# A change to a kernel

A Trainium2 kernel in raw Bass. Each change is traced through the code before it is run; then its result is given, and at the end why.

## The inputs

The reference program's inputs, by name, type and shape:

~~~text
x: float32 [6250, 128]
src: int32 [200000]
dst: int32 [200000]
edge_weight: float32 [200000]
L0_gnn_weight: float32 [3, 128, 128]
L0_gnn_w_ih: float32 [384, 128]
L0_gnn_w_hh: float32 [384, 128]
L0_gnn_b_ih: float32 [384]
L0_gnn_b_hh: float32 [384]
L1_gnn_W0: float32 [128, 128]
L1_gnn_b0: float32 [128]
L1_gnn_W1: float32 [128, 128]
L1_gnn_b1: float32 [128]
L1_gnn_W2: float32 [128, 128]
L1_gnn_b2: float32 [128]
~~~

## The kernel

This version passes the check below. Parts that the changes do not touch are left out, as marked.

~~~python
from contextlib import ExitStack
import concourse.bass as bass
from concourse import mybir
F32 = mybir.dt.float32
I32 = mybir.dt.int32
I16 = mybir.dt.int16
F16 = mybir.dt.float16
BF16 = mybir.dt.bfloat16
ALU = mybir.AluOpType
ACT = mybir.ActivationFunctionType
P = 128
N_NODES = 6250
# ... lines 13 to 28 left out
SUB = GW // 4
PARTS = GW // SUB
# ... lines 31 to 34 left out
SLAB_TILES = [(0, 13), (13, 25), (25, 37), (37, 49)]
SLABS = len(SLAB_TILES)
SHORT = SLAB_TILES[-1][1] - SLAB_TILES[-1][0]
assert all(h1 - h0 == SHORT for h0, h1 in SLAB_TILES[1:])
PIECES = 2
SH = 13
RUN_SPANS = 4
RUN = 224
RUN_BASE = N_EDGES - P * RUN
RUN_BUFS = 16
STORE = 4
STORES = RUN // STORE
STORE_TURNS = RUN_BUFS // STORE
assert STORES % STORE_TURNS == 0 and STORES * STORE == RUN
NO_SUM = P * RUN
# ... lines 50 to 55 left out
WIN = 2
# ... lines 57 to 59 left out
LANES = SPAN_PAIRS
GATHERS = NODES // WIN // LANES
WINDOWS = GATHERS * LANES
FOREIGN = P
LEAP = 336
REACH = 416
LEAPS = -(-N_EDGES // LEAP)
LAST_LEAP = (N_EDGES - REACH) // LEAP
assert LAST_LEAP * LEAP + REACH == N_EDGES and REACH >= LEAP + SHARE
AHEAD_SPANS = 4
# ... lines 70 to 82 stand in the diff
UNIT = BATCH
UNIT_WINDOWS = [(0, 5), (5, 10), (10, 14)]
UNIT_BANKS = [0, 2, 5]
UNITS = len(UNIT_WINDOWS)
# ... lines 87 to 92 stand in the diff
RZ_GATES_AT, IH_GATES_AT = 1, 2
FIRST_BATCH = 1
TURNS = {12: [(0, 4), (1, 7)], 13: [(2, 4)], 14: [(3, 4), (4, 7)], 15: [(5, 4), (6, 7)], 16: [(7, 7)], 17: [(8, 7)],
         18: [(9, 7)], 19: [(10, 7)], 20: [(11, 7)], 22: [(12, 7)]}
X_KEPT_AT = 23
PAIRS = GROUPS // 2
# ... lines 99 to 109 left out
def gnn_program(nc, x, src, dst, firsts, nodes, edges, edge_weight, gnn_w, w_ih, w_hh, b_ih, b_hh,
                W0, b0, W1, b1, W2, b2, out):
    ctx = ExitStack()
    with ctx:
# ... lines 114 to 122 left out
        sum_rows = nc.dram_tensor("sum_rows", [P * RUN + 1, P], F32).ap()
# ... lines 124 to 126 left out
        def group_slab(g, s):
            h0, h1 = SLAB_TILES[s]
            rows = adj_w[0:SIZE].rearrange("(g e) -> g e", e=PARTS * P * ROW)[bass.ds(g, 1), P * PARTS * SUB * h0:P * PARTS * SUB * h1]
            return rows.rearrange("o (p e) -> (o p) e", p=P)
        def strip_pieces(g, u):
            rows = adj_w[0:SIZE].rearrange("(g e) -> g e", e=PARTS * P * ROW)[bass.ds(g, 1), :]
            first = P * PARTS * SUB * SLAB_TILES[0][1]
            return (rows[:, 0:first].rearrange("o (s p u e) -> u (o p) s e", s=1, p=P, u=PARTS)[u],
                    rows[:, first:].rearrange("o (s p u e) -> u (o p) s e", s=SLABS - 1, p=P, u=PARTS)[u])
# ... lines 136 to 154 left out
        assert 23 * P <= ROW
        wT = sb("wT", [P, 9, P])
        run_bufs = sb("run_bufs", [P, RUN_BUFS, P])
        run_edges = sb("run_edges", [P, RUN, 3])
# ... lines 159 to 194 left out
        run_from = sb("run_from", [LANES, WIN, RUN_SPANS])
        run_last = sb("run_last", [LANES, WIN, RUN_SPANS])
        run_lane = sb("run_lane", [LANES, WIN, RUN_SPANS])
        run_mask = sb("run_mask", [LANES, WIN, RUN_SPANS])
        run_ends = sb("run_ends", [LANES, 2, WIN, RUN_SPANS], I32)
# ... lines 200 to 286 left out
        s_leap = sem("s_leap")
        s_index = sem("s_index")
        s_near = [sem(f"s_near{b}") for b in range(2)]
        s_steps = sem("s_steps")
# ... lines 291 to 312 left out
        s_bmm = sem("s_bmm")
        s_bev = sem("s_bev")
# ... lines 315 to 321 left out
        s_place = sem("s_place")
        s_none = sem("s_none")
# ... lines 324 to 327 left out
        s_stored = [sem(f"s_stored{b}") for b in range(STORE_TURNS)]
        s_ends = [sem(f"s_ends{i}") for i in range(RUN_SPANS)]
        s_last = sem("s_last")
# ... lines 331 to 341 left out
        s_mark_pool = sem("s_mark_pool")
        s_mark_pe = sem("s_mark_pe")
# ... lines 344 to 346 left out
        N_IN = 15
        N_CONST = 19
        AHEAD = 2
        KEY_STEPS = 6
        INDEX_STEPS = 3
# ... lines 352 to 361 stand in the diff
        START = 1
        FREE = 2
        SC = 8
        SC_FIRST = 11
        STAT = 2 * PT + 2
# ... lines 367 to 371 left out
        EARLY = len([j for j, (c, n) in enumerate(CHUNKS) if (c + n) * P <= DENSE * GW])
        MASK_STEPS = 5
        PLACE_STEPS = 10 + WIN * RUN_SPANS
# ... lines 375 to 393 left out
        widths = [ROWS * LANES, 2 * (2 + WPARTS) * LANES, 4 * SLOTS, 2 * 3 * SLOTS, 2 * REACH // 2, BUFS * BATCH * P // 2,
                  BUFS * BATCH * KINDS * WIDE // 2, FUSED_TILES * SPAN]
        starts_at = [sum(widths[:i]) for i in range(len(widths) + 1)]
        assert starts_at[-1] <= NODES + 6 * GW
# ... lines 398 to 400 left out
        columns = columns.bitcast(BF16).rearrange("p (b n k w t) -> p b n k w t", b=2, n=BATCHES, k=2 + WPARTS, t=2)
        edges_now = edges_now[0:LANES, :].rearrange("p (b e k) -> p b e k", b=2, k=3)
        near = near[0:LANES, :].bitcast(I16).rearrange("p (b e) -> p b e", b=2)
        hot_lo = hot_lo.bitcast(BF16).rearrange("p (b w x) -> p b w x", b=BUFS, w=BATCH)
        hot = hot.bitcast(BF16).rearrange("p (b k w x) -> p b k w x", b=BUFS, w=BATCH, k=KINDS)
        run_low = late[:, 0:RUN]
        run_nodes = run_bufs[:, 0:2, :].rearrange("p b f -> p (b f)")[:, 0:RUN]
# ... lines 408 to 410 left out
        def end_buf(span, d, part):
            return 2 * (WIN * span + d) + part
        assert end_buf(RUN_SPANS, 0, 0) <= RUN_BUFS and starts_at[-1] + P // 2 <= NODES + 6 * GW
        def sums_kept(b):
            return sum_rows[0:P * RUN, :].rearrange("(p e) f -> p e f", e=RUN)[:, STORE * b:STORE * (b + 1), :]
        def sums_made(b):
            return run_bufs[:, b % STORE_TURNS * STORE:(b % STORE_TURNS + 1) * STORE, :]
        def stored_by(turn, q):
            by_sp = [len(range(q, STORES, STORE_TURNS)), len(range(q, STORES - LAST_STORES, STORE_TURNS))]
            return 16 * sum(by_sp[min(t, 1)] for t in range(turn))
# ... lines 421 to 426 left out
        def hot_before(t, k=0):
            return BATCHES * sum(map(hot_steps, range(t))) + k * hot_steps(t)
        def evicted(t, k=0):
            return UNITS * (EV + BATCHES * sum(map(evictions, range(t))) + k * evictions(t))
        def column_steps(t):
            return COL_STEPS if has_weights(t) else 2
        def columns_before(t):
            return sum(map(column_steps, range(t)))
        def gates_at(t):
# ... lines 436 to 445 stand in the diff
            v = columns[:, par, k, kind, :, :].rearrange("p w (o t) -> p w o t", o=1)
            return v.to_broadcast([P, BATCH, width // 2, 2])
        def every_window(iota, width):
            return iota[:, :].rearrange("p (o x t) -> p o x t", o=1, t=2).to_broadcast([P, BATCH, width // 2, 2])
        def stage(i, dt=F32):
# ... lines 451 to 474 left out
        def res_tile(t, n=1):
            return shared[:, bass.ds(t * P, n * P)]
        def group(t, g):
            return t[:, bass.ds(g * GW, GW)]
# ... lines 479 to 482 left out
        def _(sp):
# ... lines 484 to 492 left out
            sp.dma_start(sum_rows[NO_SUM:NO_SUM + 1, 0:P - 1], zeros).then_inc(s_none, 16)
            sp.dma_start(sum_rows[NO_SUM:NO_SUM + 1, P - 1:P], zeros[:, 0:1]).then_inc(s_none, 16)
            sp.wait_ge(s_wsrc, 2 * 16 * WIN)
            sp.wait_ge(s_pad, 1)
            sp.dma_start(run_edges[:, :, :].rearrange("p e k -> p (e k)").bitcast(I32),
                         edges[RUN_BASE:N_EDGES, :].rearrange("(p e) k -> p (e k)", e=RUN)).then_inc(s_list, 16)
            sp.dma_start(Y[:, 0:FULL, :], x[0:FULL * P, :].rearrange("(t p) f -> p t f", p=P)).then_inc(s_xin, 16)
            sp.dma_start(Y[0:TAIL, FULL, :], x[FULL * P:N_NODES, :]).then_inc(s_xin, 16)
            def layer_streams(adj, first, layers):
                with sp.Fori(0, layers) as l:
                    with sp.Fori(0, GROUPS) as g:
                        n = (first + l) * GROUPS + g
                        for s, (h0, h1) in enumerate(SLAB_TILES):
                            sp.wait_ge(s_used, SLABS * n + s + 1)
                            sp.dma_start(slab(s).rearrange("p u h c -> p u (h c)"),
                                         strips(adj)[:, bass.ds(PARTS * g, PARTS), h0 * SUB:h1 * SUB])\
                              .then_inc(s_slab[s], 16)
            def dense_slab(layer, g, s):
                sp.wait_ge(s_used, SLABS * (layer * DENSE + g) + s + 1)
                sp.dma_start(slab(s).rearrange("p u h c -> p (u h c)"), group_slab(g, s)).then_inc(s_slab[s], 16)
            def store_sums(turn, b):
                sp.wait_ge(s_acc, RUN * turn + STORE * (b + 1))
                sp.dma_start(sums_kept(b), sums_made(b)).then_inc(s_stored[b % STORE_TURNS], 16)
            def sums_due(slab_used):
                return [b for b in range(STORES - LAST_STORES) if max(PACE_FIRST + PACE_SLABS * STORE * (b + 1) // PACE, 0) == slab_used]
            def dense_streams(layer, first=0):
                for g in range(first, DENSE):
                    for s in range(SLABS):
                        dense_slab(layer, g, s)
                        if g or layer:
                            for b in sums_due(SLABS * (g - 1 if g else DENSE - 1) + s):
                                store_sums(1 + (layer if g else layer - 1), b)
# ... lines 525 to 528 left out
            def store_strips(t):
                span = ORDER[t]
                group, par = divmod(span, 2)
                for b in range(STRIPS_PER_GATHER):
                    done = BATCHES * t + STRIP_BATCHES * (b + 1)
                    for n in range(done - STRIP_BATCHES, done):
                        for i in rounds_at(n - STORE_LAG):
                            if i % STORE == STORE - 1:
                                store_sums(0, i // STORE)
                    sp.wait_ge(s_bev, evicted(t, STRIP_BATCHES * (b + 1)))
                    sp.dma_start(strip_rows(adj_h)[STRIPS_PER_GATHER * span + b:STRIPS_PER_GATHER * span + b + 1, :, :]
                                 .rearrange("o p e -> (o p) e"),
                                 strip_h[:, b, :, :].rearrange("p h c -> p (h c)")).then_inc(s_sh[b], 16)
                    if has_weights(t):
                        column = strip_w[:, 1 - par, b, :, :]
                        first, later = strip_pieces(group, STRIPS_PER_GATHER * par + b)
                        sp.dma_start(first, column[:, 0:SH, :].rearrange("p (s h) c -> p s (h c)", s=1))\
# ... lines 546 to 550 left out
            def spans_done():
# ... lines 552 to 555 left out
                sp.wait_ge(s_bmm, UNITS * (BUFS + BATCHES * GATHERS))
# ... lines 557 to 566 left out
            with sp.If(fits):
# ... lines 568 to 582 left out
                def stream_counts(l, i, r, s):
                    h0, h1 = HALF_TILES[s]
                    sp.wait_ge(s_used_h, HALVES * (GROUPS * l + 2 * i + r) + s + 1)
                    sp.dma_start(counts_slab(r, s)[:, :, 0:h1 - h0, :].rearrange("p u h c -> p u (h c)"),
                                 strips(adj_h)[:, bass.ds(2 * PARTS * i + PARTS * r, PARTS), h0 * SUB:h1 * SUB])\
# ... lines 588 to 594 left out
                for use, (s, r) in enumerate((s, r) for s in range(HALVES) for r in range(2)):
# ... lines 596 to 610 left out
                for c, (k0, k1) in enumerate(OUT_CHUNKS):
# ... lines 612 to 617 left out
            with sp.Else():
# ... lines 619 to 626 left out
                with sp.Fori(0, BLOCKS) as b:
                    block_edges = bass.ds(b * EB, EB)
                    sp.wait_ge(s_bv, START + BV * b)
                    cols = [(src_c, src), (dst_c, dst)]
                    for k, (t, a) in enumerate(cols):
                        sp.dma_start(t[:, :], a[block_edges].rearrange("(p o) -> p o", o=1)).then_inc(s_ld[k], 16)
                    for k, (t, a) in enumerate(((src_r, src), (dst_r, dst), (w_r, edge_weight))):
# ... lines 634 to 640 left out
                for j, (c, n) in enumerate(CHUNKS):
# ... lines 642 to 649 left out
        def _(pool):
            pool.iota(bases[:, :, 0:RUN_SPANS], pattern=[[1, WIN], [SPAN, RUN_SPANS]], base=FIRST_RUN * SPAN,
# ... lines 652 to 674 left out
            pool.iota(bases[:, :, RUN_SPANS:GATHERS], pattern=[[1, WIN], [SPAN, FIRST_RUN]], base=0,
# ... lines 676 to 678 left out
            pool.iota(own_i[:, :, 0:RUN_SPANS], pattern=[[1, WIN], [SPAN, RUN_SPANS]], base=FIRST_RUN * SPAN,
                      channel_multiplier=WIN).then_inc(s_const, 1)
            pool.iota(own_i[:, :, RUN_SPANS:GATHERS], pattern=[[1, WIN], [SPAN, FIRST_RUN]], base=0,
                      channel_multiplier=WIN).then_inc(s_const, 1)
            pool.iota(lane_firsts, pattern=[[RUN, P - 1]], base=RUN, channel_multiplier=0,
# ... lines 684 to 686 left out
            def add_own(t, par):
                pool.tensor_copy(stage(weights_now), weights_of(par)).then_inc(s_own, 1)
                for to, own in ((key_now, own_key), (lo_now, own_lo)):
                    slots = stage(to).rearrange("p (d e) -> p d e", e=SHARE)[:, :, OWN:SHARE]
                    pool.tensor_copy(slots, own[:, :, bass.ds(t, 1)]).then_inc(s_own, 1)
            def near_rows(g, buf, fetch=False):
                made = [0]
                def index_step(ins):
                    made[0] += 1
                    ins.then_inc(s_index, 1)
                    pool.wait_ge(s_index, INDEX_STEPS * g + made[0])
                    pool.sem_inc(s_mark_pool, 1)
                pool.wait_ge(s_leap, g + 1)
                pool.sem_inc(s_mark_pool, 1)
                index_step(pool.tensor_scalar(leap_f[:, :], n_leaps[:, :], -1.0, float(LAST_LEAP), ALU.add, ALU.min))
                index_step(pool.tensor_scalar(leap_i[:, buf:buf + 1], leap_f[:, :], 0.0, float(LEAP), ALU.max, ALU.mult))
                if fetch:
                    gather_near(buf)
                index_step(pool.tensor_scalar(leap_start[:, buf:buf + 1], leap_f[:, :], 0.0, float(LEAP), ALU.max, ALU.mult))
                assert made[0] == INDEX_STEPS
            def gather_near(buf):
                pool.indirect_dma_start(out=near[:, buf, :], out_offset=None,
                                        in_=nodes.rearrange("(e o) -> e o", o=1),
                                        in_offset=bass.IndirectOffsetOnAxis(ap=leap_i[:, buf:buf + 1], axis=0))\
                    .then_inc(s_near[buf], 16)
            def take_places(g, buf):
                pool.wait_ge(s_steps, WIN * (g + 1))
                pool.sem_inc(s_mark_pool, 1)
# ... lines 715 to 718 left out
                pool.tensor_scalar(take_now[:, :], steps_in[:, :], leap_start[:, buf:buf + 1], float(N_EDGES - OWN),
                                   ALU.add, ALU.min).then_inc(s_take, 1)
                pool.wait_ge(s_take, g + 1)
                pool.sem_inc(s_mark_pool, 1)
            def gather(par, d):
                pool.indirect_dma_start(out=edges_now[:, par, d * SHARE:d * SHARE + OWN, :].bitcast(I32)
# ... lines 725 to 731 stand in the diff
                    ins.then_inc(s_colv, 1)
                    pool.wait_ge(s_colv, columns_before(t) + made[0])
                    pool.sem_inc(s_mark_pool, 1)
                pool.wait_ge(s_cola, t + 1)
                pool.sem_inc(s_mark_pool, 1)
                def batches(kind):
# ... lines 738 to 743 stand in the diff
                    col_step(pool.tensor_copy(part, rest.to_broadcast([P, BATCHES, BATCH, 2])))
                    if p < WPARTS - 1:
                        col_step(pool.tensor_tensor(rest, rest, part[:, :, :, 0:1], ALU.subtract))
                assert made[0] == column_steps(t)
            for par in range(2):
                pool.memset(edges_now[:, par, :, :], 0.0).then_inc(s_zero_hot, 1)
            pool.wait_ge(s_zero_hot, 2)
            for g in range(2):
                near_rows(g, g, fetch=True)
            take_places(0, 0)
            for d in range(WIN):
                gather(0, d)
            near_rows(2, 0, fetch=True)
            pool.wait_ge(s_wsrc, 16 * WIN)
            pool.sem_inc(s_mark_pool, 1)
            take_places(1, 1)
            for d in range(WIN):
                gather(1, d)
            def fetch_round(turn, i):
                if i >= RUN_BUFS:
                    if i % STORE == 0:
                        use, q = divmod(i // STORE - STORE_TURNS, STORE_TURNS)
                        pool.wait_ge(s_stored[q], stored_by(turn, q) + 16 * (use + 1))
                    pool.wait_ge(s_acc, RUN * turn + i - RUN_BUFS + 2)
# ... lines 768 to 825 stand in the diff
            for buf in range(2):
                pool.wait_ge(s_near[buf], 16 * ((GATHERS + 4 - buf) // 2))
            def fetch_rows(layer):
                pool.wait_ge(s_rows, 2 * 16 * (layer + 1))
                if layer:
                    pool.wait_ge(s_flipr, (GROUPS - DENSE) * layer)
                else:
                    pool.wait_ge(s_fagg, GATE_ORDER.index(GATHERS - 1) + 1)
                for i in range(RUN):
                    if i and i % PACE == 0:
                        used = PACE_FIRST + PACE_SLABS * (i // PACE)
                        pool.wait_ge(s_used, SLABS * (1 + DENSE * layer) + used)
                    fetch_round(1 + layer, i)
            pool.wait_ge(s_flag, 1)
            fits = pool.value_load(flag[0:1, 0:1], min_val=0, max_val=1)
            with pool.If(fits):
# ... lines 842 to 848 stand in the diff
                    pool.wait_ge(s_bv, START + BV * (b + 1))
                    pool.sem_inc(s_mark_pool, 1)
                    for adj, val, s in ((adj_w, w_sum, s_scw), (adj_c, count, s_scc)):
                        pool.indirect_dma_start(out=adj.rearrange("(e o) -> e o", o=1),
                                                out_offset=bass.IndirectOffsetOnAxis(ap=cell[:, 0:1], axis=0),
                                                in_=val[:, :], in_offset=None, compute_op=ALU.add).then_inc(s, 16)
                    pool.wait_ge(s_scw, 16 * (b + 1))
                    pool.wait_ge(s_scc, 16 * (b + 1))
                    pool.sem_inc(s_scattered, 1)
        @block.tensor
        def _(pe):
            pe.sem_inc(s_used, SLABS)
            pe.sem_inc(s_used_h, 2 * HALVES)
            pe.sem_inc(s_evac, FREE)
            pe.sem_inc(s_act, FREE)
            pe.sem_inc(s_gate, FREE)
            for s in (s_gv, s_rz, s_n, s_ye, s_ye1, s_bv, s_scattered, s_frz, s_fgv, s_fn, s_fev, s_fgate, s_norm0, s_norm1):
                pe.sem_inc(s, START)
            pe.sem_inc(s_bmm, UNITS * BUFS)
            pe.sem_inc(s_bev, EV * UNITS)
            for s in s_sw:
                pe.sem_inc(s, 16 * PIECES)
            for s in s_sh:
                pe.sem_inc(s, 16)
            pe.sem_inc(s_cent, AHEAD)
            pe.wait_ge(s_const, N_CONST)
            def node_major(layer, w):
                for j, (c, n) in enumerate(CHUNKS):
                    pe.wait_ge(s_ye, START + NC * layer + max(j - 1, 0))
# ... lines 878 to 884 left out
                pe.wait_ge(s_ye, START + NC * layer + NC)
                pe.sem_inc(s_mark_pe, 1)
            def node_chunks(layer, lo, hi, banks):
                for j in range(lo, hi):
                    c, n = CHUNKS[j]
                    users = [i for i in range(j) if banks[i] == banks[j]]
                    if users:
                        pe.wait_ge(s_ye, START + NC * (layer - 1) + users[-1] + 1)
                    if layer == 1:
                        spans = range(c * P // SPAN, ((c + n) * P - 1) // SPAN + 1)
                        pe.wait_ge(s_fgv, START + GV * (max(map(GATE_ORDER.index, spans)) + 1))
# ... lines 896 to 912 left out
            def gates(n, par, g):
                xg = xT[:, bass.ds(g * GW, GW)]
                pe.wait_ge(s_evac, FREE + n + 1)
                pe.wait_ge(s_rz, START + 2 * n)
                pe.wait_ge(s_gv, START + GV * (n - 1) + 2 if isinstance(n, int) else START + GV * n)
# ... lines 918 to 922 left out
            def gru_layers(first, layers):
                with pe.Fori(0, layers) as l:
# ... lines 925 to 928 left out
                    pe.sem_inc(s_mark_pe, 1)
# ... lines 930 to 959 left out
            def flip_runs(layer, group):
                bank = group - DENSE
                spans = range(2 * bank, 2 * bank + 2)
                pe.wait_ge(s_joined, RUN_SPANS * (layer + 1) + spans[-1] + 1)
                pe.wait_ge(s_evac, GROUPS * layer + group - WIN + FREE + 1)
                for d in range(WIN):
                    for span in spans:
                        c = (WIN * d + span - spans[0]) * LANES
                        mm = pe.matmul(ps[:, bank, c:c + LANES], run_bufs[0:LANES, end_buf(span, d, 0), :],
# ... lines 969 to 993 left out
            def last_gru_layer():
                n0 = GROUPS
                first = EARLY
                gates(GROUPS - 1, 1, GROUPS - 1)
                node_chunks(2, 4, first, THIRD_BANKS)
                aggregate(n0, 0, slabs=range(1, 2), chunks_of=2, skipped=SKIPPED)
                node_chunks(2, first, NC, THIRD_BANKS)
# ... lines 1001 to 1043 left out
            def first_messages(lo, hi):
                for c in range(lo, hi):
                    p, part = divmod(c, 2)
# ... lines 1047 to 1078 left out
            def halves_of_group(l, i, par, parts, fresh=False):
                for s in parts:
                    h0, h1 = HALF_TILES[s]
                    pe.wait_ge(s_slab_h[HALVES * par + s], 16 * (PAIRS * l + i + 1))
                    for h in range(h0, h1):
                        if fresh and l == 0:
                            p, k = divmod(h, PT)
# ... lines 1086 to 1090 left out
                        for part in (Y_high, Y_low):
                            mm = pe.matmul(ps[:, par, 0:GW], part[:, h, :], counts_slab(par, s)[:, :, h - h0, :],
                                           start=(h == 0 and part is Y_high), stop=(h == TILES - 1 and part is Y_low))
# ... lines 1094 to 1137 left out
            def slots_to_partitions(t, n_gates=None):
# ... lines 1139 to 1141 left out
                for kind, v in enumerate((key_now, lo_now, weights_now)):
# ... lines 1143 to 1145 left out
            def build_unit(buf, a, weighted):
                w0, w1 = UNIT_WINDOWS[a]
                for w in range(w0, w1):
                    for part in range(WPARTS if weighted else 1):
                        for d in range(WIN):
# ... lines 1151 to 1155 left out
                            elif part == 0:
                                rhs = hot[slots, buf, 0:2, w, 0:TILES]
                            else:
                                rhs = hot[slots, buf, 1 + part, w, 0:TILES]
                                sums = sums[:, 1, :]
                            mm = pe.matmul(sums, hot_lo[slots, buf, w, :], rhs, start=(part == 0),
                                           stop=(not weighted or part == WPARTS - 1))
                mm.then_inc(s_bmm, 1)
            def add_tiles(strip, lo, hi):
                for h in range(lo, hi):
                    mm = pe.matmul(ps[:, AGG_BANK, 0:SPAN], Y[:, h, :],
                                   strip_w[:, bass.ds(strip, 1), :, h, :].rearrange("p o b c -> p (o b) c"),
# ... lines 1168 to 1170 left out
            def flip_run(r):
                n = GATE_ORDER.index(FIRST_RUN + r)
                pe.wait_ge(s_joined, r + 1)
                pe.wait_ge(s_fev, START + n)
                for d in range(WIN):
                    at = d * LANES
                    mm = pe.matmul(ps[:, RUN_BANK, at:at + LANES], run_bufs[0:LANES, end_buf(r, d, 0), :],
                                   ident[0:LANES, 0:LANES], start=True, stop=True)
                mm.then_inc(s_fagg, 1)
            def state_of(n):
                span = GATE_ORDER[n] if isinstance(n, int) else n
                return xT[:, bass.ds(span * SPAN, SPAN)]
# ... lines 1183 to 1210 left out
            def build_counts(t):
                pe.wait_ge(s_cola, t + 1)
                for k in range(BATCHES):
                    n = BATCHES * t + k
                    if k == TRANSPOSE_AT:
                        turned = [j for m, some in TURNS.items() for j, bank in some if m < n and bank == COLUMN_BANK]
                        if turned:
                            pe.wait_ge(s_xt, turned[-1] + 1)
                        slots_to_partitions(t + 1)
# ... lines 1220 to 1228 stand in the diff
                hot0 = hot_before(RUN_SPANS) + HOT * BATCHES * w
                ev0 = evicted(RUN_SPANS) + EV * UNITS * BATCHES * w
                pe.wait_ge(s_cola, t + 1)
                for k in range(BATCHES):
                    if k == TRANSPOSE_AT:
                        slots_to_partitions(t + 1, n_gates)
# ... lines 1235 to 1240 left out
                    for a in range(UNITS):
                        if isinstance(w, int) and w == 0 and k == 0:
                            pe.wait_ge(s_bev, ev0 - UNITS + a + 1)
                        else:
                            pe.wait_ge(s_bev, ev0 + EV * (UNITS * k - UNITS + a + 1))
                        build_unit(k % BUFS, a, True)
                    if added is not None:
                        if k == FIRST_BATCH:
                            pe.wait_ge(s_fev, START + added)
                            pe.wait_ge(s_bev, ev0)
                        if k >= FIRST_BATCH:
                            lo, hi = (TILES * (k + e - FIRST_BATCH) // (BATCHES - FIRST_BATCH) for e in range(2))
# ... lines 1253 to 1258 left out
            pe.wait_ge(s_wt, 2)
            for l, bank in enumerate((3, 5, 6)):
                pe.matmul(ps[:, bank, 0:3 * P], gw_turned[:, l, :], ih_turned, start=True, stop=True).then_inc(s_mp, 1)
            slots_to_partitions(0)
            pe.wait_ge(s_wt, 5)
# ... lines 1264 to 1271 stand in the diff
            with pe.Fori(0, FIRST_RUN // 2 - 1) as i:
                with pe.Fori(0, 2) as slot:
                    w = 2 * i + slot + 2
                    build_span(w, slot, 2 * i + slot + 1, 2 * i + slot)
            pe.wait_ge(s_fev, START + FIRST_RUN - 1)
            pe.wait_ge(s_bev, evicted(GATHERS))
            pe.wait_ge(s_cola, GATHERS + 1)
            for c, n in enumerate(range(FIRST_RUN - 2, GATHERS)):
# ... lines 1280 to 1287 left out
                if c < RUN_SPANS:
# ... lines 1289 to 1295 left out
            with pe.Else():
# ... lines 1297 to 1302 left out
                with pe.Fori(0, N_LAYERS) as l:
# ... lines 1304 to 1307 left out
                    with pe.Fori(0, GROUPS // 2) as i:
                        for par in range(2):
                            n = n0 + 2 * i + par
                            aggregate(n, par, last=False)
                            pe.matmul(ps[:, par, 0:GW], wcur[:, :], in_units(xT[:, bass.ds((2 * i + par) * GW, GW)]),
                                      start=False, stop=True).then_inc(s_agg, 1)
                layer_norm(1)
                for j, (c, n) in enumerate(CHUNKS):
# ... lines 1316 to 1322 left out
        def _(act):
# ... lines 1324 to 1327 left out
            for k, b in enumerate((b0, b1, b2)):
# ... lines 1329 to 1335 left out
            def evac_runs(layer, group):
                bank = group - DENSE
                act.wait_ge(s_flipr, 2 * layer + bank + 1)
                act.wait_ge(s_gate, GROUPS * layer + group + 1)
                act.activation(aggS[bank].rearrange("p (w d) -> p d w", d=WIN),
                               ps[:, bank, 0:GW].rearrange("p (d w) -> p d w", d=WIN), ACT.Copy).then_inc(s_evac, 1)
            def keep_rows(layer, j0, j1):
                t0, t1 = j0 * CHUNK, min(j1 * CHUNK, TILES)
                act.wait_ge(s_ye, START + NC * layer + j1)
# ... lines 1345 to 1356 left out
            def take_matrix(l):
                act.dma_start(wT[:, 0:3, :].rearrange("p (o c) f -> p o (c f)", o=1),
                              m_keep[bass.ds(l, 1)].rearrange("l p f -> p l f")).then_inc(s_mat, 16)
            def take_chunks(layer, lo, hi, banks):
                for j in range(lo, hi):
                    c, n = CHUNKS[j]
                    act.wait_ge(s_yp, NC * (layer - 1) + j + 1)
                    act.activation(Y[:, c:c + n, :], ps[:, banks[j], 0:n * P].rearrange("p (c f) -> p c f", f=P), ACT.Copy)\
                       .then_inc(s_ye, 1)
            def gru_layers(first, layers):
# ... lines 1367 to 1390 left out
            def keep_norm(p, banks):
                act.wait_ge(s_stat0, STAT * (p + 1))
                for bank, (k0, k1) in zip(banks, PAIR_CHUNKS):
                    for k in range(k0, k1):
                        act.activation(res_tile(PT * p + k), ps[:, bank, (k - k0) * P:(k - k0 + 1) * P], ACT.Identity,
                                       bias=shifts[:, k:k + 1], scale=scales[:, bass.ds(PT * p + k, 1)]).then_inc(s_norm0, 1)
            def first_highs(lo, hi):
                for c in range(lo, hi):
                    p, part = divmod(c, 2)
                    act.wait_ge(s_yp1, c + 1)
                    act.wait_ge(s_stat0, STAT * (p + 1))
                    k0, k1 = PAIR_CHUNKS[part]
# ... lines 1403 to 1433 left out
            def last_gru_layer():
                n0 = GROUPS
                first = EARLY
# ... lines 1437 to 1554 left out
            def evac_span(t):
                n_gates = gates_at(t)
                dense, par = ORDER[t], ORDER[t] % 2
                for k in range(BATCHES):
# ... lines 1559 to 1575 left out
                    b, part = divmod(k, STRIP_BATCHES)
# ... lines 1577 to 1581 left out
                    for a in range(UNITS):
                        act.wait_ge(s_bmm, UNITS * (BUFS + n) + a + 1)
                        c0, (w0, w1) = part * UNIT * WIN, UNIT_WINDOWS[a]
                        for kind, strip in enumerate(kept):
                            act.activation(strip[:, :, c0:c0 + UNIT * WIN].rearrange("p h (d j) -> p d h j", d=WIN)[:, :, :, w0:w1],
                                           psum_unit(a)[:, :, kind, :, :].rearrange("p d j h -> p d h j"), ACT.Copy)\
                               .then_inc(s_bev, 1)
# ... lines 1589 to 1648 left out
        def _(dve):
            dve.memset(Y[:, FULL, :], 0.0).then_inc(s_pad, 1)
            def take_node_major(layer):
                for j, (c, n) in enumerate(CHUNKS):
                    dve.wait_ge(s_yp, NC * layer + j + 1)
# ... lines 1654 to 1676 left out
            def mark_runs():
# ... lines 1678 to 1681 left out
                dve.tensor_tensor(ends[:, 1:RUN], run_nodes[:, 1:RUN], run_nodes[:, 0:RUN - 1], ALU.is_equal).then_inc(s_mask, 1)
            def point_runs():
                sources = run_edges[:, :, 0].bitcast(I32)
                dve.wait_ge(s_acc, RUN)
# ... lines 1686 to 1691 left out
            def place_ends():
                made = [0]
                def place_step(ins):
                    made[0] += 1
                    ins.then_inc(s_place, 1)
                    dve.wait_ge(s_place, made[0])
# ... lines 1698 to 1701 left out
                dve.wait_ge(s_start, RUN_SPANS)
# ... lines 1703 to 1721 left out
            def sum_row(turn, i):
# ... lines 1723 to 1725 left out
                dve.wait_ge(s_prod, done - turn)
# ... lines 1727 to 1732 left out
            def add_rows(layer, slot, part=range(SLOT_NEXT)):
                first = rounds_by(slot)
                for i in range(first + part.start, min(first + part.stop, rounds_by(slot + 1))):
                    row = run_bufs[:, i % RUN_BUFS, :]
                    dve.wait_ge(s_row[i % RUN_BUFS], 16 * (RUN // RUN_BUFS * (1 + layer) + i // RUN_BUFS + 1))
# ... lines 1738 to 1740 left out
            def join_ends(turn, spans):
                for span in spans:
                    dve.wait_ge(s_ends[span], 16 * 2 * WIN * (turn + 1))
                    first = end_buf(span, 0, 0)
                    both = run_bufs[0:LANES, first:first + 2 * WIN, :].rearrange("p (d h) f -> p h d f", h=2)
                    dve.tensor_tensor(both[:, 0], both[:, 0], both[:, 1], ALU.add).then_inc(s_joined, 1)
# ... lines 1747 to 1793 left out
            def statistics(p, banks):
                dve.wait_ge(s_flip0, p + 1)
                dve.wait_ge(s_norm0, START + PT * p)
                dve.sem_inc(s_mark_dve, 1)
# ... lines 1798 to 1801 left out
                dve.sem_inc(s_mark_dve, 1)
# ... lines 1803 to 1805 left out
                dve.reciprocal(scales[:, bass.ds(PT * p, PT)], deviations[:, :]).then_inc(s_stat0, 1)
                dve.wait_ge(s_stat0, STAT * p + 2 * PT + 1)
                dve.scalar_tensor_tensor(out=shifts[:, :], in0=moments[:, :, 0:1].rearrange("p k o -> p (k o)"), scalar=-1.0,
                                         in1=scales[:, bass.ds(PT * p, PT)], op0=ALU.mult, op1=ALU.mult).then_inc(s_stat0, 1)
# ... lines 1810 to 1816 left out
            def first_lows(lo, hi):
                for c in range(lo, hi):
                    p, part = divmod(c, 2)
                    k0, k1 = PAIR_CHUNKS[part]
# ... lines 1821 to 1826 left out
            def last_gru_layer():
# ... lines 1828 to 1848 left out
                join_ends(2, range(RUN_SPANS))
# ... lines 1850 to 1861 left out
            def finish(p, c):
# ... lines 1863 to 1869 left out
                dve.sem_inc(s_mark_dve, 1)
# ... lines 1871 to 1873 left out
                dve.sem_inc(s_mark_dve, 1)
# ... lines 1875 to 1881 left out
            def count_layers():
                for l in range(N_LAYERS):
                    if l:
# ... lines 1885 to 1890 left out
                        for j, (c, n) in enumerate(CHUNKS):
# ... lines 1892 to 1896 left out
                    if l < N_LAYERS - 1:
                        with dve.Fori(0, GROUPS) as g:
                            dve.wait_ge(s_act, FREE + l * GROUPS + g + 1)
                            dve.sem_inc(s_mark, 1)
                            dve.tensor_reduce(x_tops[:, bass.ds(g, 1)], group(xT, g), mybir.AxisListType.X, ALU.max)\
# ... lines 1902 to 1907 left out
                dve.wait_ge(s_stat1, STAT1 * PAIRS)
                for k in range(LAST_ACT, PT):
                    t = PT * (PAIRS - 1) + k
                    dve.tensor_scalar(res_tile(t), res_tile(t), scales[:, k:k + 1], shifts[:, k:k + 1], ALU.mult, ALU.add)\
                       .then_inc(s_norm1, 1)
# ... lines 1913 to 1930 stand in the diff
                    dve.tensor_scalar(counted[:, 0:REACH], near[:, buf, :], bases[:, d, bass.ds(g, 1)], 0.0, ALU.is_lt,
                                      ALU.add, accum_out=steps_in[:, d:d + 1]).then_inc(s_steps, 1)
            def make_keys(t, par):
                made = [OWN_TILES]
                def key_step(ins):
# ... lines 1936 to 1941 left out
                for d in range(WIN):
                    key_step(dve.tensor_scalar(by_share(stage(hits))[:, d, 0:OWN], nodes_of(par, d), bases[:, d, bass.ds(t, 1)],
                                               0.0, ALU.is_equal, ALU.add, accum_out=found[:, d, bass.ds(t, 1)]))
# ... lines 1945 to 1950 left out
                assert made[0] == OWN_TILES + KEY_STEPS
# ... lines 1952 to 1956 left out
            def first_columns():
# ... lines 1958 to 1965 left out
                for kind in range(2):
                    col_step(dve.tensor_copy(columns[:, 0, :, kind, :, :], batches(kind).to_broadcast([P, BATCHES, BATCH, 2])))
                rest = batches(2)
                for p in range(WPARTS if has_weights(0) else 0):
                    part = columns[:, 0, :, 2 + p, :, :]
                    col_step(dve.tensor_copy(part, rest.to_broadcast([P, BATCHES, BATCH, 2])))
                    if p < WPARTS - 1:
                        col_step(dve.tensor_tensor(rest, rest, part[:, :, :, 0:1], ALU.subtract))
                assert made[0] == column_steps(0)
# ... lines 1975 to 1995 left out
            def hot_span(t):
                par, n_gates = t % 2, gates_at(t)
                dve.wait_ge(s_colv, columns_before(t + 1))
                for k in range(BATCHES):
                    if k == KEYS_AT:
                        dve.wait_ge(s_colp, t + 1)
                        make_keys(t + 1, 1 - par)
                    if k == STEPS_AT:
                        count_steps(t + 2, par, t // 2 + 1)
                    if k == LEAPS_AT:
# ... lines 2006 to 2010 left out
                    n = BATCHES * t + k
                    buf = k % BUFS
                    dve.wait_ge(s_bmm, UNITS * (n + 1))
# ... lines 2014 to 2023 left out
                    sum_batch(n - SUM_LAG)
# ... lines 2025 to 2041 left out
            hot_span(0)
            hot_span(1)
            mark_runs()
            dve.wait_ge(s_wtp, 1)
            dve.tensor_tensor(brz[:, :], bih[:, 0:2], bhh[:, 0:2], ALU.add).then_inc(s_brz, 1)
# ... lines 2047 to 2056 stand in the diff
            dve.wait_ge(s_start, RUN_SPANS)
            dve.tensor_scalar(run_mask[:, :, :], run_from[:, :, :], 0.0, 0.0, ALU.is_ge, ALU.add,
                              accum_out=covered[:, 1:2]).then_inc(s_found, 1)
            dve.wait_ge(s_cov, 1)
            dve.tensor_scalar(flag[:, :], ps[0:1, COVER_BANK, 0:1], float(N_EDGES + RUN_SPANS * SPAN), None, ALU.is_equal).then_inc(s_flag, 1)
            for n in range(FIRST_RUN - 2, GATHERS):
# ... lines 2063 to 2067 left out
            with dve.If(fits):
                point_runs()
                add_rows(0, -1)
                for g in range(GROUPS):
                    if g == DENSE - 1:
                        join_ends(1, range(RUN_SPANS))
# ... lines 2074 to 2078 left out
            with dve.Else():
# ... lines 2080 to 2084 left out
                with dve.Fori(0, BLOCKS) as b:
# ... lines 2086 to 2094 left out
                    strip, major, minor, col, rep, keep, m1, m2, turn = (scal[:, i:i + 1] for i in range(9))
# ... lines 2096 to 2112 left out
                    step(dve.tensor_scalar(tjunk, thresholds[:, :], m1, 0.0, ALU.is_le, ALU.add,
                                           accum_out=turn))
                    step(dve.scalar_tensor_tensor(out=turn, in0=turn, scalar=float(-WIN * UNIT), in1=col,
                                                  op0=ALU.mult, op1=ALU.add))
                    step(dve.scalar_tensor_tensor(out=col, in0=turn, scalar=-0.5, in1=col,
# ... lines 2118 to 2130 left out
                    dve.sem_inc(s_mark_dve, 1)
                    step(dve.tensor_tensor(cell[:, :], part_i[:, 0:1], part_i[:, 1:2], ALU.add))
                    assert done[0] == BV
# ... lines 2134 to 2136 left out
                with dve.Fori(0, N_LAYERS) as l:
                    dve.wait_ge(s_evac, FREE + (N_LAYERS + l) * GROUPS)
                    dve.tensor_copy(wcur[:, :], wT[:, bass.ds(6 + l, 1), :].rearrange("p o f -> p (o f)")).then_inc(s_cur, 1)
                    dve.tensor_copy(bcur[:, :], bg[:, bass.ds(l, 1)]).then_inc(s_cur, 1)
# ... lines 2141 to 2146 left out
def kernel(**inputs):
# ... lines 2148 to 2155 left out
    inputs["edges"] = _np.stack([_np.asarray(inputs["src"]), weight_bits, _np.asarray(inputs["dst"])], axis=1)
# ... lines 2157 to 2165 left out
~~~

## The check

Each version is built for the chip and then run in the instruction-level simulator with its race detector on. The run must end, and the outputs must be finite and agree with the reference within bounds. A version can fail by a data race, a semaphore race, a deadlock, NaN or inf, wrong values, a read of memory that it has not written, or a refusal by the build. The simulator fills memory that was never written with NaN and refuses most reads of bytes that still belong to an earlier tile.

## Change 1, to the kernel above

~~~diff
--- before.py
+++ after.py
@@ -70,13 +70,10 @@
 FIRST_RUN = GATHERS - RUN_SPANS
 ORDER = [*range(FIRST_RUN, GATHERS), *range(FIRST_RUN)]
 GATE_ORDER = [*range(FIRST_RUN - 1), *range(FIRST_RUN, GATHERS), FIRST_RUN - 1]
-RUN_SLOTS = range(RUN_SPANS + 1, GATHERS - 4)
-RUN_BATCHES, RUN_PER_BATCH = 4, 3
-assert len(RUN_SLOTS) * RUN_BATCHES * RUN_PER_BATCH >= RUN
 LAST_STORES = 2
-SCALE_LAG, SUM_LAG, STORE_LAG = 3, 5, 6
-PLACE_SLOT, ENDS_SLOT = 25, 25
-LOOP_LEAD = 164
+SCALE_LAG, SUM_LAG, STORE_LAG = 2, 4, 5
+PLACE_SLOT, ENDS_SLOT = 25, 26
+MARKS_PER_BATCH = 6
 TAIL_TILES = [0, 6, 15, 24, 33, 42, TILES]
 BATCH = 14
 BUFS = 2
@@ -87,6 +84,12 @@
 WPARTS = 3
 KINDS = 1 + WPARTS
 SPAN = WIN * LANES
+RUN_SLOTS = range(RUN_SPANS + 1, GATHERS - 3)
+BATCH_ROWS = [2, 2, 1, 1, 2, 1, 0, 2]
+MORE_AT, MORE_EVERY = 6, 5
+SLOT_ROWS = [[n + (k == MORE_AT and s % MORE_EVERY == 0) for k, n in enumerate(BATCH_ROWS)] for s in range(len(RUN_SLOTS))]
+assert sum(map(sum, SLOT_ROWS)) == RUN
+ENDS = 2 * WIN * RUN_SPANS
 STRIP_BATCHES = SUB // WIN // BATCH
 STRIPS_PER_GATHER = SPAN // SUB
 BATCHES = STRIPS_PER_GATHER * STRIP_BATCHES
@@ -352,10 +355,10 @@
         OWN_TILES = 4
         COL_STEPS = 2 * WPARTS + 1
         HOT = 3
-        KEYS_AT, STEPS_AT, LEAPS_AT = 2, 3, 5
+        KEYS_AT, STEPS_AT, LEAPS_AT = 2, 3, 0
         TRANSPOSE_AT = 5
         FETCH_AT = 3, 5
-        NEAR_AT = 7
+        NEAR_AT = 2
         OWN_STEPS = 3
         RZ_AT, MIX_AT, TANH_AT, BLEND_AT = 1, 4, 4, 6
         GATE_PARTS = 2
@@ -436,10 +439,17 @@
             return t - RUN_SPANS - 2 if t >= RUN_SPANS + 2 else None
         def rounds_at(n):
             slot, k = divmod(n, BATCHES)
-            if n < 0 or slot not in RUN_SLOTS or k >= RUN_BATCHES:
+            if slot not in RUN_SLOTS:
                 return range(0)
-            first = RUN_PER_BATCH * (RUN_BATCHES * RUN_SLOTS.index(slot) + k)
-            return range(min(first, RUN), min(first + RUN_PER_BATCH, RUN))
+            s = RUN_SLOTS.index(slot)
+            first = sum(map(sum, SLOT_ROWS[:s])) + sum(SLOT_ROWS[s][:k])
+            return range(first, first + SLOT_ROWS[s][k])
+        def ends_at(n):
+            slot, k = divmod(n, BATCHES)
+            if slot < ENDS_SLOT:
+                return range(0)
+            first = (slot - ENDS_SLOT) * sum(BATCH_ROWS) + sum(BATCH_ROWS[:k])
+            return range(min(first, ENDS), min(first + BATCH_ROWS[k], ENDS))
         def in_pairs(v):
             return v.rearrange("p w (x t) -> p w x t", t=2)
         def values(par, kind, k, width):
@@ -725,7 +735,7 @@
                                         .rearrange("p e k -> p (e k)"), out_offset=None, in_=edges,
                                         in_offset=bass.IndirectOffsetOnAxis(ap=take_now[:, d:d + 1], axis=0))\
                     .then_inc(s_wsrc, 16)
-            def make_columns(t, par):
+            def make_columns(t, par, n):
                 made = [0]
                 def col_step(ins):
                     made[0] += 1
@@ -738,6 +748,7 @@
                     return transposed[:, kind, :].rearrange("p (n w o) -> p n w o", w=BATCH, o=1)
                 for kind in range(2):
                     col_step(pool.tensor_copy(columns[:, par, :, kind, :, :], batches(kind).to_broadcast([P, BATCHES, BATCH, 2])))
+                fetch_batch(n)
                 rest = batches(2)
                 for p in range(WPARTS if has_weights(t) else 0):
                     part = columns[:, par, :, 2 + p, :, :]
@@ -768,58 +779,60 @@
                 pool.indirect_dma_start(out=run_bufs[:, i % RUN_BUFS, :], out_offset=None, in_=y_rows if turn else x,
                                         in_offset=bass.IndirectOffsetOnAxis(ap=run_edges[:, i, 0:1].bitcast(I32), axis=0))\
                     .then_inc(s_row[i % RUN_BUFS], 16)
-            def fetch_ends(turn, spans):
-                for b in range(STORES - LAST_STORES if turn else STORES, STORES):
+            def fetch_end(span, d, part):
+                pool.indirect_dma_start(out=run_bufs[0:LANES, end_buf(span, d, part), :], out_offset=None, in_=sum_rows,
+                                        in_offset=bass.IndirectOffsetOnAxis(ap=run_ends[:, part, d, span:span + 1], axis=0))\
+                    .then_inc(s_ends[span], 16)
+            def fetch_ends(turn):
+                for b in range(STORES - LAST_STORES, STORES):
                     pool.wait_ge(s_acc, RUN * turn + STORE * (b + 1))
                     pool.dma_start(sums_kept(b), sums_made(b)).then_inc(s_last, 16)
                 for q in range(STORE_TURNS):
                     pool.wait_ge(s_stored[q], stored_by(turn + 1, q))
-                if turn:
-                    pool.wait_ge(s_last, 16 * LAST_STORES * turn)
-                if not turn:
-                    pool.wait_ge(s_place, PLACE_STEPS)
-                    pool.wait_ge(s_none, 32)
-                for span in spans:
-                    for d in range(WIN):
-                        for part in range(2):
-                            pool.indirect_dma_start(out=run_bufs[0:LANES, end_buf(span, d, part), :], out_offset=None,
-                                                    in_=sum_rows, in_offset=bass.IndirectOffsetOnAxis(
-                                                        ap=run_ends[:, part, d, span:span + 1], axis=0))\
-                                .then_inc(s_ends[span], 16)
+                pool.wait_ge(s_last, 16 * LAST_STORES * turn)
+                for e in range(ENDS):
+                    fetch_end(e // (2 * WIN), e // 2 % WIN, e % 2)
+            def batch_begun(n):
+                pool.wait_ge(s_bmm, UNITS * (BUFS + n) + 1)
+                pool.sem_inc(s_mark_pool, 1)
             def fetch_batch(n):
-                for c, i in enumerate(rounds_at(n)):
-                    if c == 0:
-                        pool.wait_ge(s_bmm, UNITS * (BUFS + n))
-                        pool.sem_inc(s_mark_pool, 1)
+                if rounds_at(n) or ends_at(n):
+                    batch_begun(n)
+                for i in rounds_at(n):
                     if i == 0:
                         pool.wait_ge(s_list, 16)
                         pool.wait_ge(s_mask, 2)
                     fetch_round(0, i)
+                for e in ends_at(n):
+                    if e == 0:
+                        for q in range(STORE_TURNS):
+                            pool.wait_ge(s_stored[q], stored_by(1, q))
+                        pool.wait_ge(s_place, PLACE_STEPS)
+                        pool.wait_ge(s_none, 32)
+                    fetch_end(e // (2 * WIN), e // 2 % WIN, e % 2)
             def prepare_span(t):
                 par = t % 2
                 n = BATCHES * t
-                for k in range(2):
-                    fetch_batch(n + k)
+                fetch_batch(n)
                 pool.wait_ge(s_key, OWN_TILES + KEY_STEPS * (t + 2))
                 pool.wait_ge(s_colp, t + 1)
                 pool.sem_inc(s_mark_pool, 1)
                 add_own(t + 1, 1 - par)
+                fetch_batch(n + 1)
+                near_rows(t + 3, 1 - par)
+                batch_begun(n + NEAR_AT)
+                gather_near(1 - par)
+                fetch_batch(n + 2)
                 take_places(t + 2, par)
-                if t in (ENDS_SLOT, ENDS_SLOT + 1):
-                    first = RUN_SPANS // 2 * (t - ENDS_SLOT)
-                    fetch_ends(0, range(first, first + RUN_SPANS // 2))
-                fetch_batch(n + 2)
-                for d, k in enumerate(FETCH_AT):
-                    pool.wait_ge(s_bmm, UNITS * (BUFS + n + k))
-                    pool.sem_inc(s_mark_pool, 1)
-                    gather(par, d)
-                    if d == 0:
-                        fetch_batch(n + k)
-                make_columns(t + 1, 1 - par)
-                near_rows(t + 3, 1 - par)
-                pool.wait_ge(s_bmm, UNITS * (BUFS + n + NEAR_AT))
-                pool.sem_inc(s_mark_pool, 1)
-                gather_near(1 - par)
+                batch_begun(n + FETCH_AT[0])
+                gather(par, 0)
+                fetch_batch(n + 3)
+                fetch_batch(n + 4)
+                batch_begun(n + FETCH_AT[1])
+                gather(par, 1)
+                fetch_batch(n + 5)
+                make_columns(t + 1, 1 - par, n + 6)
+                fetch_batch(n + 7)
             for t in range(GATHERS):
                 prepare_span(t)
             pool.wait_ge(s_steps, WIN * (GATHERS + 2))
@@ -842,7 +855,7 @@
                 pool.wait_ge(s_mask, MASK_STEPS)
                 for layer in range(N_LAYERS - 1):
                     fetch_rows(layer)
-                    fetch_ends(1 + layer, range(RUN_SPANS))
+                    fetch_ends(1 + layer)
             with pool.Else():
                 pool.wait_ge(s_zero, 16 * 2 * STRIPS)
                 with pool.Fori(0, BLOCKS) as b:
@@ -1220,9 +1233,11 @@
                     if k == TRANSPOSE_AT + 1:
                         pe.wait_ge(s_cola, t + 2)
                     turn_inputs(n)
+                    for _ in range(MARKS_PER_BATCH):
+                        pe.sem_inc(s_mark_pe, 1)
                     pe.wait_ge(s_hot, hot_before(t, k + 1))
-                    pe.wait_ge(s_bev, evicted(t, k))
                     for a in range(UNITS):
+                        pe.wait_ge(s_bev, evicted(t, k) - UNITS + a + 1 if n else a + 1)
                         build_unit(k % BUFS, a, False)
             def build_span(w, strip, added, n_gates):
                 t = RUN_SPANS + w
@@ -1264,8 +1279,6 @@
             pe.wait_ge(s_me, N_LAYERS)
             for t in range(RUN_SPANS):
                 build_counts(t)
-                for _ in range(LOOP_LEAD // RUN_SPANS):
-                    pe.sem_inc(s_mark_pe, 1)
             pe.wait_ge(s_xt, NC)
             build_span(0, None, None, None)
             build_span(1, 1, 0, None)
@@ -1913,18 +1926,18 @@
             def by_share(v):
                 return v.rearrange("p (d e) -> p d e", e=SHARE)
             def count_leaps(g):
-                if not isinstance(g, int) or g:
+                if g:
                     dve.wait_ge(s_index, INDEX_STEPS * g)
                     dve.wait_ge(s_leap, g)
-                if not isinstance(g, int) or g >= 2:
-                    dve.wait_ge(s_steps, WIN * g)
+                if g >= 2:
+                    dve.wait_ge(s_steps, WIN * (g - 1) if g > 2 else WIN * g)
                 dve.tensor_scalar(counted[:, :], firsts_s[:, :], bases[:, 0, bass.ds(g, 1)], 0.0, ALU.is_lt, ALU.add,
                                   accum_out=n_leaps[:, :]).then_inc(s_leap, 1)
             def count_steps(g, buf, use):
                 dve.wait_ge(s_near[buf], 16 * (use + 1))
                 if not isinstance(g, int) or g:
                     dve.wait_ge(s_take, g)
-                dve.wait_ge(s_leap, max(g, 1) + 1 if isinstance(g, int) else g + 1)
+                dve.wait_ge(s_leap, g + 2 if g >= 2 else 2)
                 for d in range(WIN):
                     if not isinstance(g, int) or g or d:
                         dve.wait_ge(s_steps, WIN * g + d)
@@ -2047,10 +2060,8 @@
             for t in range(2, GATHERS):
                 if t == PLACE_SLOT:
                     place_ends()
-                if t == ENDS_SLOT + 1:
-                    join_ends(0, range(RUN_SPANS // 2))
                 hot_span(t)
-            join_ends(0, range(RUN_SPANS // 2, RUN_SPANS))
+            join_ends(0, range(RUN_SPANS))
             dve.wait_ge(s_key, OWN_TILES + KEY_STEPS * (GATHERS + 1))
             dve.wait_ge(s_steps, WIN * (GATHERS + 2))
             dve.tensor_reduce(covered[:, 0:1], found[:, :, real], mybir.AxisListType.XY, ALU.add).then_inc(s_found, 1)
~~~

### Trace

1. Hunks in order.
 - Constants: `SCALE_LAG, SUM_LAG, STORE_LAG` 3,5,6 to 2,4,5; `ENDS_SLOT` 25 to 26; `LOOP_LEAD` replaced by `MARKS_PER_BATCH`.
 - `RUN_SLOTS`, `BATCH_ROWS`, `SLOT_ROWS`, `ENDS` added.
 - `LEAPS_AT` 5 to 0, `NEAR_AT` 7 to 2.
 - `rounds_at` rewritten, `ends_at` new.
 - `make_columns` takes `n` and fetches rows midway (`s_colv`, `columns`).
 - Pool: `fetch_end`, `fetch_ends`, `batch_begun`, `fetch_batch`, `prepare_span` reordered (`s_bmm`, `s_leap`, `s_index`, `s_near`, `s_take`, `s_ends`, `run_bufs`, `near`, `leap_*`).
 - PE: `s_bev` waited per unit in `build_counts`; marks moved.
 - DVE: `count_leaps`/`count_steps` thresholds; one `join_ends(0, ...)` after all spans.

2. Row table. 49 tiles and 14 groups give NODES 6272, GW 448, SUB 112, SPAN 224, LANES 112, GATHERS 28, BATCHES 2*(112//2//14) = 8. `BATCH_ROWS` has 8 entries summing to 11. `RUN_SLOTS` is 5..24, 20 slots: 220, plus one for s = 0, 5, 10, 15 gives 224. The assert holds. Rows 0,1 fall at n = 40; rows 222,223 at n = 199. A negative n gives slot -1, which is not in `RUN_SLOTS`, so the dropped guard is harmless.

3. Ends table. ENDS = 16. Slot 26 takes e 0..10; slot 27 takes 11,12 then 13,14 then 15. `end_buf(e//4, e//2%2, e%2)` equals e, so each buffer is filled once and each `s_ends[span]` gets 4*16, as `join_ends` expects with `16 * 2 * WIN`.

4. Are ends fetched over live rows or before the stores land? The last sum is at n = 199+4 = 203. SP stores block 55 at n = 204, inside slot 25. At e == 0 Pool waits `s_stored[q]` for `stored_by(1, q)` = 16*14 on all four q, the full DMA count, then `s_place` and `s_none` 32. A store itself waited on `s_acc`, so all sums have read their rows. Closed by those waits. Can SP reach block 55? Its stores precede only the `s_bev` wait of their own strip, and DVE sums one batch earlier; it can.

5. Row buffer reuse: can Pool hang in `fetch_round`? Row i needs the store of the block ending at row i-13. With the 12-row slots, 14 rows fit in 9 batches (2+12), so that row is at least 8 batches back; its store comes at lag 5, three batches behind. The SP strip block holding that n starts no later, and needs only earlier evictions. The sum of row i-15 is older still. Nothing there needs Pool at the current batch.

6. Shorter scale lag. Assume the scaling work at batch n needs rows of n-2 (its lines are left out). Middle span, n0 = 8t:
 - `fetch_batch(n0)` needs unit 0 of n0, whose columns came from span t-1.
 - Before `fetch_batch(n0+1)` Pool waits `s_key` from DVE at k = 2; DVE must finish k = 1, needing batch n0-1 built and rows n0-3 summed.
 - Gather near and row n0+2 need unit 0 of n0+2, so eviction at n0+1 and rows n0-1: issued.
 - `take_places` needs DVE at k = 3, which needs batch n0 built.
 - Batch n0+3 needs rows n0; batch n0+5 needs rows n0+2: both issued.
 - `make_columns` needs `s_cola` t+2, from the transposes at k = 5; even scaling at batch 6 needs only rows n0+4.
 No cycle appears. A row fetch inside `make_columns` uses absolute `s_bmm` values and does not touch `made`.

7. Leaps now precede steps. In span t DVE does `count_leaps(t+3)` at k = 0, then `count_steps(t+2)` at k = 3; the call line is left out, but `near_rows(t+3)` waiting `s_leap` t+4 fits it. Is `counted` written twice unordered? The new leap wait is `WIN * (g - 1)` = 2(t+2), exactly both steps of t+1. First trip g = 3: 4, met by steps 0 and 1. `count_steps(g)` then waits `g + 2`: for g = 2, value 4, met by leaps 0..3. Last, g = 29: 31, met by leap 30. For g = 2 the initial leap keeps 4, and steps 0,1 keep 2. Ordered both ways, and each value has been issued before.

8. `n_leaps`: overwritten for t+3 after `s_index` 3(t+3), the end of `near_rows(t+2)`, which Pool ran in span t-1 (for t = 0, in its prologue). No cycle; no early overwrite.

9. Riskiest move: `near_rows(t+3)` now runs before `take_places(t+2)`, whose `s_steps` wait once stood ahead of it. `near[1-par]` was last read by `count_steps(t+1)`. The earlier `take_places(t+1)` waited `WIN * (g + 1)` = 2(t+2), covering both reads. For t = 0 the prologue `take_places(1, 1)` waited 4. `leap_start[1-par]` was last read by that same take, followed by `s_take`. `leap_i[1-par]` was read by the near gather for t+1, whose completion DVE waited for before those steps. The old gather cannot still be live.

10. `take_now`: overwritten for t+2 after the `s_key` wait, whose keys needed the gathered edges of t+1. `edges_now[par]` is refilled after batch n0+3 begins; key and own-copy readers of t fed transposes in slot t-1, hence earlier batches.

11. The wait on batch n+7 is gone, so Pool may run into the next span when it has no rows. Does it overwrite `weights_now`? `add_own(t+2)` waits `s_colp` t+2 and `s_key`. `columns[1-par]` is written after `batch_begun(n + 5)`, unconditional, so span t-1's hot work is done.

12. PE per-unit wait. For n = 1: EV*3+3-3+a+1, which is unit a of batch 0 evicted, with EV*3 preset. For n = 0 the values 1..3 are preset. Evictions are one per unit throughout the first four spans. Unit 0 may now write while ACT reads unit 1 of the previous batch. `UNIT_BANKS` 0, 2, 5 separate them; a unit needs 5*2*49*4 = 1960 bytes per kind, two banks at most: 0-1, 2-3, 5-6. Under the Trainium skill's PSUM page a collision needs the same bank and quadrant, so these are apart. `start` on single count matmuls accumulates nothing across units.

13. Marks: 6*8*4 = 192 against 164. No printed wait reads `s_mark_pe`.

14. `join_ends` moved last: `flip_run` waits `s_joined` and is called in the tail loop, after the spans; `gates_at` reaches only 27-6 = 21, no run span. Pool's next writes into `run_bufs` wait on `s_fagg`. Turn 1 of `fetch_ends` keeps its `s_last` and `s_stored` waits.

15. Rows now finish in slot 25, after `place_ends` has started. Its printed names (`run_from`, `run_last`, `run_lane`, `run_mask`, `run_ends`) are separate from `run_bufs`; lines 1698 to 1701 and 1703 to 1721 and the scratch they use are left out, so a shared scratch cannot be excluded.

16. Weighing: no printed line gives a fault. The riskiest new access is the near gather issued before the take, closed by the previous span's `pool.wait_ge(s_steps, WIN * (g + 1))`. Residual doubt lies in hidden scaling and placing lines, where a race or hang would come first. The forecast is a pass.

Verdict before the run: it passes the check (chance of passing: 80 in 100).

### Result

The version passed the check. It also gave the right result on a Trainium2 chip.

## Why change 1 passed

A near version deadlocked:

~~~text
DeadlockException: Deadlock detected!
simulate(): machine quiescent with 12 timeline(s) still parked — deadlock:
  Core 0: DVE waits for an instruction of its own.
  The program has branches, so an instruction said to be still to come may never run.
  Core 0: DVE is stuck at I-19407 (EventSemaphore, just before kernel.py:1944): s_leap (Sem164) is 2 and must be >= 3. DVE I-19414 (TensorScalarPtr, kernel.py:1934) would add 1, but comes 4 instructions after this wait, on the same engine; 28 more instructions would add to it.
[cut]
~~~

From that version to this one:

~~~diff
--- before.py
+++ after.py
@@ -1938,5 +1938,5 @@
                 if not isinstance(g, int) or g:
                     dve.wait_ge(s_take, g)
-                dve.wait_ge(s_leap, g + 2)
+                dve.wait_ge(s_leap, g + 2 if g >= 2 else 2)
                 for d in range(WIN):
                     if not isinstance(g, int) or g or d:
~~~

`LEAPS_AT` moves from 5 to 0, so span t now issues `count_leaps(t+3)` before `count_steps(t+2)` at `STEPS_AT` 3. Both write `counted`, so each wait names the other's latest increment already issued on DVE.

The weak place is the start, where the new order does not yet apply. `dve.wait_ge(s_leap, g + 2 if g >= 2 else 2)` asks 2 for steps 0 and 1, after leaps 0 and 1, and 4 for steps 2, after leap 3. The return direction is `WIN * (g - 1) if g > 2 else WIN * g`: leap 2 waits for 4, and leap 3 also waits for 4.

The near version used `g + 2` throughout. With g = 1 that is 3, and the message has DVE parked with `s_leap` at 2, needing 3, while I-19414 comes four instructions later on the same engine. Its count agrees with the code: 2 + 1 + 28 = 31 leaps, numbers 0 to 30.

The deciding rule comes from the message and the code: an engine cannot pass a wait whose only remaining increments follow it in its own stream. On Pool, `near_rows(t + 3, 1 - par)` now precedes `take_places(t + 2, par)`. The preceding take's `pool.wait_ge(s_steps, WIN * (g + 1))` still protects the reused `near` buffer. The chip result was right as well.

The trace in hindsight. Step 7 decided it: it gives steps 0 and 1 the value 2, steps 2 the value 4 and steps 29 the value 31, each issued earlier. The near version fails exactly at steps 1. Step 16 ranks the near gather as riskiest, although the neighbouring version broke at step 7's wait.

Step 6 rests on left-out scaling lines, step 12 on the unprinted `evictions`, step 7 partly on the hidden `count_leaps` call, and step 14 on hidden callers of `flip_run`. The doubts in steps 15 and 16 about shared scratch and hidden scaling lines are settled for the simulator by the pass.

To carry over. When two same-engine producers that share a scratch buffer swap order inside a loop, count every prologue trip's wait against the increments already issued, since the steady-state formula may ask for one that comes later in the same stream.
